# A change to a kernel

A Trainium2 kernel in Tile. Each change is traced through the code before it is run; then its result is given, and at the end why.

## The reference

~~~python
import numpy as np
import jax
import jax.numpy as jnp
def _softmax(x, axis=-1):
    return jax.nn.softmax(x, axis=axis)
def _gelu(x):
    return jax.nn.gelu(x, approximate=True)
def _silu(x):
    return jax.nn.silu(x)
def _sigmoid(x):
    return jax.nn.sigmoid(x)
def _layernorm(x, axis=-1, eps=1e-5):
    m = jnp.mean(x, axis=axis, keepdims=True)
    v = jnp.var(x, axis=axis, keepdims=True)
    return (x - m) / jnp.sqrt(v + eps)
def _scatter_add(tgt, idx, src, axis=0):
    return tgt.at[idx].add(src)
def _segment_sum(src, seg, n):
    return jax.ops.segment_sum(src, seg, n)
kernel_name = 'mk_adj_preln_d2_adj_512_b33270'
def setup_inputs(seed: int = 0):
    np.random.seed(seed)
    _w = jnp.asarray
    def _rec_inputs():
        import jax
        import jax.numpy as jnp
        _gk = jax.random.key(seed)
        x = -0.0005207 + 1.001 * jax.random.normal(jax.random.fold_in(_gk, 1), (4096, 512), jnp.float32)
        _a = jax.random.bernoulli(jax.random.fold_in(_gk, 2), 0.00195312, (4096, 4096))
        _a = jnp.logical_or(_a, jnp.swapaxes(_a, -1, -2))
        _a = jnp.logical_or(_a, jnp.eye(4096, dtype=bool))
        _af = _a.astype(jnp.float32)
        _af = _af * jax.random.uniform(jax.random.fold_in(_gk, 3), (4096, 4096), jnp.float32, 0.05, 1e+09)
        adj = _af
        return x, adj
    x, adj = _rec_inputs()
    def _L0_gnn_setup():
        import jax, jax.numpy as jnp
        import numpy as np
        N, IN_DIM, H, D = (4096, 512, 8, 64)
        NEG = -1000000000.0
        key = jax.random.key(seed)
        k1, k2, k3, k4, k5, k6 = jax.random.split(key, 6)
        data = jax.random.normal(k1, (N, IN_DIM), dtype=jnp.float32)
        r = jax.random.uniform(k2, (N, N), dtype=jnp.float32)
        connectivity = jnp.where(r < 0.05, 0.0, NEG).astype(jnp.float32)
        lim_w = float(np.sqrt(6.0 / (IN_DIM + H * D)))
        W = jax.random.uniform(k3, (H * D, IN_DIM), jnp.float32, -lim_w, lim_w)
        b = jnp.zeros((H * D,), jnp.float32)
        lim_p = float(np.sqrt(6.0 / (H * D + 1)))
        src_proj = jax.random.uniform(k4, (1, H, D), jnp.float32, -lim_p, lim_p)
        trg_proj = jax.random.uniform(k5, (1, H, D), jnp.float32, -lim_p, lim_p)
        return {'data': data, 'connectivity': connectivity, 'W': W, 'b': b, 'src_proj': src_proj, 'trg_proj': trg_proj}
    _L0_gnn_all = _L0_gnn_setup()
    _L0_gnn_in = {k: v for k, v in _L0_gnn_all.items() if k in ('W', 'b', 'src_proj', 'trg_proj', )}
    del _L0_gnn_all
    def _L1_gnn_setup():
        import jax, jax.numpy as jnp
        import numpy as np
        N = 4096
        INPUT_DIM = 512
        KEY_DIM = 64
        OUT_DIM = 512
        N_HEADS = 8
        def _xavier_normal(key, shape, gain):
            fan_in, fan_out = (shape[-2], shape[-1])
            std = gain * (2.0 / (fan_in + fan_out)) ** 0.5
            return jax.random.normal(key, shape, dtype=jnp.float32) * std
        key = jax.random.key(seed)
        kx, ka, kk, kq, kv, ko = jax.random.split(key, 6)
        gain = 2.0 ** 0.5
        node_matrix = jax.random.normal(kx, (N, INPUT_DIM), dtype=jnp.float32)
        adjacency_matrix = jax.random.randint(ka, (N, N), 0, 2).astype(jnp.float32)
        Wks = _xavier_normal(kk, (N_HEADS, INPUT_DIM, KEY_DIM), gain)
        Wqs = _xavier_normal(kq, (N_HEADS, INPUT_DIM, KEY_DIM), gain)
        Wvs = _xavier_normal(kv, (N_HEADS, INPUT_DIM, KEY_DIM), gain)
        Wo = _xavier_normal(ko, (N_HEADS, KEY_DIM, OUT_DIM), gain)
        return {'node_matrix': node_matrix, 'adjacency_matrix': adjacency_matrix, 'Wks': Wks, 'Wqs': Wqs, 'Wvs': Wvs, 'Wo': Wo}
    _L1_gnn_all = _L1_gnn_setup()
    _L1_gnn_in = {k: v for k, v in _L1_gnn_all.items() if k in ('Wks', 'Wqs', 'Wvs', 'Wo', )}
    del _L1_gnn_all
    return {
        "x": x,
        "adj": adj,
        "L0_gnn_W": _L0_gnn_in["W"],
        "L0_gnn_b": _L0_gnn_in["b"],
        "L0_gnn_src_proj": _L0_gnn_in["src_proj"],
        "L0_gnn_trg_proj": _L0_gnn_in["trg_proj"],
        "L1_gnn_Wks": _L1_gnn_in["Wks"],
        "L1_gnn_Wqs": _L1_gnn_in["Wqs"],
        "L1_gnn_Wvs": _L1_gnn_in["Wvs"],
        "L1_gnn_Wo": _L1_gnn_in["Wo"],
    }
def reference(x, adj, L0_gnn_W, L0_gnn_b, L0_gnn_src_proj, L0_gnn_trg_proj, L1_gnn_Wks, L1_gnn_Wqs, L1_gnn_Wvs, L1_gnn_Wo):
    import jax
    import jax.numpy as jnp
    def _L0_gnn_ref(data, connectivity, W, b, src_proj, trg_proj):
        import jax, jax.numpy as jnp
        import numpy as np
        N, IN_DIM, H, D = (4096, 512, 8, 64)
        NEG = -1000000000.0
        data1 = (data @ W.T + b).reshape(N, H, D)
        src = jnp.einsum('nhd,xhd->nh', data1, src_proj)
        trg = jnp.einsum('nhd,xhd->nh', data1, trg_proj)
        e = src.T[:, :, None] + trg.T[:, None, :]
        e = jnp.where(e >= 0, e, 0.01 * e)
        e = e + connectivity[None, :, :]
        scores = jax.nn.softmax(e, axis=-1)
        out = jnp.einsum('hnm,hmd->hnd', scores, data1.transpose(1, 0, 2))
        out = out.transpose(1, 0, 2).reshape(N, H * D)
        return out
    def _L1_gnn_ref(node_matrix, adjacency_matrix, Wks, Wqs, Wvs, Wo):
        import jax, jax.numpy as jnp
        import numpy as np
        N = 4096
        INPUT_DIM = 512
        KEY_DIM = 64
        OUT_DIM = 512
        N_HEADS = 8
        def _xavier_normal(key, shape, gain):
            fan_in, fan_out = (shape[-2], shape[-1])
            std = gain * (2.0 / (fan_in + fan_out)) ** 0.5
            return jax.random.normal(key, shape, dtype=jnp.float32) * std
        n = adjacency_matrix.shape[0]
        adj = jnp.maximum(adjacency_matrix, jnp.eye(n, dtype=adjacency_matrix.dtype))
        keys = jnp.einsum('nj,hjk->hnk', node_matrix, Wks)
        queries = jnp.einsum('nj,hjk->hnk', node_matrix, Wqs)
        values = jnp.einsum('nj,hjk->hnk', node_matrix, Wvs)
        key_dim = Wks.shape[-1]
        atts = jnp.einsum('hqk,hmk->hqm', queries, keys) / key_dim ** 0.5
        atts = atts - 1e+16 * (1.0 - adj)[None, :, :]
        atts = jax.nn.softmax(atts, axis=-1)
        return jnp.einsum('hqm,hmk,hko->qo', atts, values, Wo)
    h = jnp.maximum(_layernorm(x, axis=-1), 0.0)
    x = x + _L0_gnn_ref(h, adj, L0_gnn_W, L0_gnn_b, L0_gnn_src_proj, L0_gnn_trg_proj)
    h = jnp.maximum(_layernorm(x, axis=-1), 0.0)
    x = x + _L1_gnn_ref(h, adj, L1_gnn_Wks, L1_gnn_Wqs, L1_gnn_Wvs, L1_gnn_Wo)
    return x
_drawn_inputs = setup_inputs
def setup_inputs(seed=0):
    import zlib
    import numpy as np
    out = dict(_drawn_inputs(seed))
    spreads = {'L0_gnn_b': (0.0, 0.1)}
    factors = {}
    for name, (base, spread) in spreads.items():
        noise = np.random.default_rng([zlib.crc32(name.encode()), seed]).standard_normal(out[name].shape)
        drawn = base * np.exp(spread * noise) if base else spread * noise
        out[name] = jnp.asarray(drawn.astype(out[name].dtype))
    for name, factor in factors.items():
        out[name] = (out[name] * factor).astype(out[name].dtype)
    return out
~~~

## The kernel

This version passes the check below. Parts that the changes do not touch are left out, as marked.

~~~python
from collections import deque
from contextlib import ExitStack
import concourse.bass as bass
import concourse.tile as tile
from concourse import mybir
from concourse._compat import with_exitstack
from concourse.masks import make_identity
F32 = mybir.dt.float32
F32R = mybir.dt.float32r
BF16 = mybir.dt.bfloat16
I32 = mybir.dt.int32
AF = mybir.ActivationFunctionType
ALU = mybir.AluOpType
AX = mybir.AxisListType
PSUM = bass.MemoryType.PSUM
DRAM = bass.MemoryType.DRAM
P = 128
# ... lines 18 to 27 left out
class Background:
# ... lines 29 to 31 left out
    def add(self, gen):
        self.queue.append(gen)
# ... lines 34 to 41 left out
    def close(self):
        while self.open:
            self.step()
# ... lines 45 to 47 left out
class Later:
# ... lines 49 to 51 left out
    def add(self, lag, fn, *args):
        self.due.append((self.now + lag, fn, args))
        self.due = deque(sorted(self.due, key=lambda d: d[0]))
# ... lines 55 to 59 left out
    def flush(self):
        while self.due:
            _, fn, args = self.due.popleft()
            fn(*args)
# ... lines 64 to 78 left out
):
    nc = tc.nc
    N, DM = x.shape
    H, D = src_proj.shape[1:]
    HD = H * D
    NB = N // P
    KC = DM // P
    HC = HD // P
    W = 512
    RB = W // P
    NW = N // W
    GC = 8
    NG = NB // GC
    RPT = P // H
    assert DM == 512 and HD == 512 and D == 64 and N % 2048 == 0
    const = ctx.enter_context(tc.tile_pool(name="const", bufs=1))
    dram = ctx.enter_context(tc.tile_pool(name="dram", bufs=1, space=DRAM))
    ident = const.tile([P, P], F32, name="ident")
    make_identity(nc, ident)
    identb = const.tile([P, P], BF16, name="identb")
    nc.vector.tensor_copy(identb, ident)
    ones = const.tile([P, P], F32, name="ones")
    nc.gpsimd.memset(ones, 1.0)
    onesb = const.tile([P, P], BF16, name="onesb")
    nc.gpsimd.memset(onesb, 1.0)
    headb = const.tile([P, 32], BF16, name="headb")
# ... lines 105 to 114 stand in the diff
    nc.gpsimd.memset(nbound, -BOUND1)
    d1_d = dram.tile([P, NB, HD], F32, name="d1_d")
    v0_d = dram.tile([HC, P, NB, 2 * D], F32, name="v0_d")
    s_d = dram.tile([NB, P, H], F32, name="s_d")
    t_d = dram.tile([NB * H, P], F32, name="t_d")
    r_d = dram.tile([NB * H, P], F32, name="r_d")
    den_d = dram.tile([2, 4, W], F32, name="den_d")
    rec_d = dram.tile([2, 2, W], F32, name="rec_d")
    x1_d = dram.tile([N, DM], F32, name="x1_d")
    k_d = dram.tile([HC, NG, P, 2, GC // 2, 2 * P], F32, name="k_d")
    v1_d = dram.tile([HC, NG, P, GC, 2 * D], F32, name="v1_d")
    q_d = dram.tile([NW, HC, P, 2, W], F32, name="q_d")
    pen0_d = dram.tile([N // 512, P, 4, W], BF16, name="pen0_d")
    w1_d = dram.tile([3, 2, P, 2, KC, HD // 2], F32, name="w1_d")
    kg_d = dram.tile([P, HC, N], F32, name="kg_d")
    qg_d = dram.tile([P, HC, N], F32, name="qg_d")
    stat = ctx.enter_context(tc.tile_pool(name="stat", bufs=1))
    amax = stat.tile([P, NB], F32, name="amax")
    top = stat.tile([P, NB], F32, name="top")
    kn = stat.tile([P, NW], F32, name="kn")
    qn = stat.tile([P, NW], F32, name="qn")
    flags = stat.tile([P, 2], I32, name="flags")
    mvl = stat.tile([P, RB, 2], F32, name="mvl")
    px = ctx.enter_context(tc.tile_pool(name="mx1", bufs=1))
# ... lines 139 to 152 left out
    def normalizer(pool, xt, mv, rstd):
        nc.vector.reciprocal(rstd, rstd)
# ... lines 155 to 164 left out
    def tops(nb):
        blk = slice(nb * RB, (nb + 1) * RB)
        nc.vector.tensor_scalar(top[:, blk], amax[:, blk], 1.0, -1.0, ALU.max, ALU.add)
# ... lines 168 to 178 left out
    def penalty(diag, dst, sl, m, nb, r):
        rb = nb * RB + r
        if m == nb:
            diag = diag()
            nc.vector.tensor_max(diag, sl[:, bass.ts(r, P)], ident)
            nc.vector.tensor_scalar(diag, diag, 0.0, -1.0, ALU.max, ALU.add)
        nc.vector.tensor_scalar(sl, sl, 0.0, -1.0, ALU.max, ALU.add)
        if m == nb:
            nc.vector.tensor_copy(sl[:, bass.ts(r, P)], diag)
        nc.vector.tensor_scalar(dst, sl, BIG, top[:, rb : rb + 1], ALU.mult, ALU.subtract)
    def features(pc, pwn, pw, pb, pst, psm, prepare=None, logits=None):
# ... lines 190 to 194 left out
        if logits is not None:
            nc.scalar.activation(pw.tile([P, 1], F32, name="first"), eps, AF.Sqrt)
            tp = pst.tile([P, 512], F32, tag="tp", name="warm")
# ... lines 198 to 206 left out
        for kc in range(KC):
            tp = pst.tile([P, 512], F32, tag="tp", name="wtp")
            for c in range(HC):
                nc.tensor.transpose(tp[:, bass.ts(c, P)], wn[:, c, bass.ts(kc, P)], ident)
# ... lines 211 to 219 left out
        def turn(k):
            nb, j = divmod(k, RB)
            tp = pst.tile([P, 512], F32, tag="tp", name="htp")
            hn = hns.pop(k)
            for kc in range(KC):
                nc.tensor.transpose(tp[:, bass.ts(kc, P)], hn[:, bass.ts(kc, P)], ident)
            if j == 0 and nb + 1 < NW:
                load(nb + 1)
            if j == 2 and nb + 1 < NW:
# ... lines 229 to 238 left out
        for k in range(NB + 1):
            if k < NB:
# ... lines 241 to 251 left out
                for n, (a, w) in enumerate(((0, 0), (0, 1), (1, 0))):
# ... lines 253 to 267 left out
    at = [[] for _ in range(NW)]
    def masks(nb, ptp):
# ... lines 270 to 272 left out
        MB = N // 512
        last = None
# ... lines 275 to 284 left out
        for m in range(MB):
            nxt = load(m + 1) if m + 1 < MB else None
            for j in range(4):
                tp = ptp.tile([P, 512], F32, tag="tp", name="atp")
                for r in range(RB):
                    nc.tensor.transpose(tp[:, bass.ts(r, P)], sl[:, r, bass.ts(j, P)], ident)
                if nxt is not None:
                    exps(nxt, j)
                if last is not None:
                    (nc.vector.tensor_copy if len(at[nb]) % 6 == 5 else nc.scalar.copy)(*last)
                    at[nb].append(last[0])
                last = slots0[(nb * NB + 4 * m + j) % (NB + 1)], tp
                yield True
            sl = nxt
        nc.scalar.copy(*last)
        at[nb].append(last[0])
    def first_masks(pool, ptp):
        MB = N // 512
        parts = [pool.tile([P, MB], F32, name=f"mx{r}") for r in range(RB)]
        nmax = pool.tile([P, RB], F32, name="nmax0")
        for r in range(RB):
            for m in range(MB):
                a = slots0[4 * m + r]
                nc.sync.dma_start(a, adj[bass.ts(r, P), bass.ts(m, 512)])
                nc.vector.tensor_reduce(parts[r][:, m : m + 1], a, AX.X, ALU.max)
                yield
            nc.vector.tensor_reduce(amax[:, r : r + 1], parts[r], AX.X, ALU.max)
            nc.vector.tensor_scalar_mul(nmax[:, r : r + 1], amax[:, r : r + 1], -1.0)
        tops(0)
        for m in range(MB):
# ... lines 315 to 319 left out
            for j in range(4):
                tp = ptp.tile([P, 512], F32, tag="tp", name="atp")
                for r in range(RB):
                    nc.tensor.transpose(tp[:, bass.ts(r, P)], slots0[4 * m + r][:, bass.ts(j, P)], ident)
                tps.append(tp)
            for j, tp in enumerate(tps):
                nc.scalar.copy(slots0[4 * m + j], tp)
                at[0].append(slots0[4 * m + j])
# ... lines 328 to 332 left out
    with ExitStack() as s0:
# ... lines 334 to 339 left out
        plg = s0.enter_context(tc.tile_pool(name="p0l", bufs=1, space=PSUM))
# ... lines 341 to 345 left out
        state = {}
        def prepare(wn):
            rows = pc.tile([H, 2, HD], F32, name="rows")
            for s, proj in enumerate((src_proj, trg_proj)):
# ... lines 350 to 352 left out
            own = ident[:H, :H].unsqueeze(2).to_broadcast([H, H, D])
            for s in range(2):
                mine = rows[:, s, :].rearrange("p (h d) -> p h d", d=D)
                nc.vector.tensor_mul(mine, mine, own)
            tp = pst.tile([P, 512], F32, tag="tp", name="rtp")
            for c in range(HC):
                for s in range(2):
                    nc.tensor.transpose(
                        tp[:, (2 * c + s) * H : (2 * c + s + 1) * H], rows[:, s, bass.ts(c, P)], ident[:H, :H]
# ... lines 362 to 364 left out
            tp = pst.tile([P, 512], F32, tag="tp", name="wap")
            for kc in range(KC + 1):
                for c in range(HC):
                    lhsT = wn[:, c, bass.ts(kc, P)] if kc < KC else bcol[:, c : c + 1].to_broadcast([P, P])
# ... lines 369 to 375 left out
            nc.vector.tensor_reduce(
                fold, ident.rearrange("p (k a) -> p a k", a=2 * H), AX.X, ALU.add
            )
        def logits(k, hT):
            nb, j = divmod(k, RB)
            if j == 0:
                state["lp"] = plg.tile([P, W], F32, name="lp")
            lp = state["lp"]
            for kc in range(KC):
                r = 32 * kc
                nc.tensor.matmul(
                    lp[r : r + 32, bass.ts(j, P)], lhsT=wa[:, kc].rearrange("p t a -> p (t a)"),
                    rhs=hT[:, bass.ts(kc, P)], start=True, stop=True, tile_position=(0, r),
                )
            if j == RB - 1:
# ... lines 391 to 396 left out
                nc.vector.tensor_add(
                    logit[:, blk].rearrange("p r s h -> p r (s h)"),
                    lp[:, : RB * 2 * H].rearrange("p (r a) -> p r a", r=RB), ba.unsqueeze(1).to_broadcast([P, RB, 2 * H]),
# ... lines 400 to 403 left out
        def values0(nb, d1):
            blk = slice(nb * RB, (nb + 1) * RB)
            for r in range(RB):
                d1h = d1[:, r, :].rearrange("p (h d) -> p h d", d=D)
                nc.gpsimd.tensor_mul(
                    d1h, d1h, wexp[:, nb * RB + r, :].unsqueeze(2).to_broadcast([P, H, D])
                )
            for c in range(HC):
                nc.sync.dma_start(v0_d[c][:, blk, :], d1[:, :, bass.ts(c, 2 * D)])
        def spreads():
            ext = pc.tile([P, P], F32, name="ext")
            nc.gpsimd.memset(ext, 0.0)
            by_head = trg.rearrange("p rb h -> p h rb")
# ... lines 417 to 419 left out
            tp = pst.tile([P, 512], F32, tag="tp", name="etp")
            nc.tensor.transpose(tp[:, :P], ext, ident)
# ... lines 422 to 424 left out
            nc.vector.tensor_scalar_mul(ediag, ident, ecol)
            tp = pst.tile([P, 512], F32, tag="tp", name="ebp")
# ... lines 427 to 429 left out
            tmax = tb[:, :H].unsqueeze(1).to_broadcast([P, NB, H])
# ... lines 431 to 439 left out
            def rows_to(rows, dst):
                flat = rows.rearrange("p rb h -> p (rb h)")
                for k in range(NB // RPT):
                    tp = pst.tile([P, 512], F32, tag="tp", name="ttp")
                    nc.tensor.transpose(tp[:, :P], flat[:, bass.ts(k, P)], ident)
# ... lines 445 to 464 left out
            nc.sync.dma_start(s_d.rearrange("rb p h -> p rb h"), src)
        bg = Background()
        late = Later()
        bg.add(first_masks(pw, pst))
        bx = Background()
        bx.add(load_amax(1, pmx))
        for nb, j, d1 in features(pc, psl, pw, pb, pst, psm, prepare, logits):
            if j == RB - 1:
                late.add(1, values0, nb, d1)
# ... lines 474 to 478 left out
            late.step()
        late.flush()
# ... lines 481 to 495 left out
    def load_weights(dst, w, kc):
        nc.sync.dma_start(
            dst.rearrange("p (h d) -> p h d", d=D), (wks, wqs, wvs)[w][:, bass.ts(kc, P), :].rearrange("h p d -> p h d")
# ... lines 499 to 515 left out
    def projections(nb, x1t, pw, weights, ph, ptp, between=None, mv=None):
# ... lines 517 to 525 left out
        nc.vector.tensor_scalar(f, amax[:, blk], 1.0, 1.0 / D**0.5, ALU.is_le, ALU.mult)
# ... lines 527 to 531 left out
        for j in range(RB):
            tp = ptp.tile([P, 512], F32, tag="tp", name="h1tp")
            for kc in range(KC):
                nc.tensor.transpose(tp[:, bass.ts(kc, P)], hn[:, bass.ts(kc, P)], ident)
# ... lines 536 to 543 left out
        parts = [(n, a, w, kc) for n, (a, w) in enumerate(((0, 0), (0, 1), (1, 0))) for kc in range(KC)]
        mp = ptp.tile([P, 512], F32, tag="tp", name="mpf")
# ... lines 546 to 550 left out
        for kind in range(2):
            sq = pw.tile([P, HC, W], BF16, name="sq")
            for c in range(HC):
                mp = ptp.tile([P, 512], F32, tag="tp", name="mpk")
                for n, a, w, kc in parts:
# ... lines 556 to 570 left out
                if kind == 0:
                    g, cp = (nb * RB) // GC, ((nb * RB) % GC) // 2
                    kd = k_d[c, g, :, :, cp : cp + RB // 2, :]
                    parts_ = hl.bitcast(F32).rearrange("p t (k n) -> p t k n", n=2 * P)
                    nc.sync.dma_start(kd[:D], parts_[:D])
                    for t in range(2):
                        nc.sync.dma_start(kd[D:, 1 - t], parts_[D:, t])
# ... lines 578 to 582 left out
            np_ = ptp.tile([P, 512], F32, tag="tp", name="mpn")
            for c in range(HC):
                r = 32 * c
                nc.tensor.matmul(
                    np_[r : r + 32, :], lhsT=headb, rhs=sq[:, c, :], start=True, stop=True, tile_position=(0, r)
# ... lines 588 to 594 left out
        for half in range(2):
            for j in range(RB):
                mp = ptp.tile([P, 512], F32, tag="tp", name="mpv")[:, : HD // 2]
                for n, a, w, kc in parts:
# ... lines 599 to 612 left out
    def denominators(pool, dsb, slot):
        nc.sync.dma_start(den_d[slot], dsb[0:P:32, :])
# ... lines 615 to 617 left out
    def reciprocals(pool, dn, slot, rb):
        rc = pool.tile([P, 8], F32, name="rc")
        nc.vector.tensor_add(rc, dn[:, 0, :], dn[:, 1, :])
        nc.vector.reciprocal(rc, rc)
        nc.sync.dma_start(rec_d[slot].rearrange("i (a b) -> (i a) b", b=8), rc)
        for i in range(2):
            nc.sync.dma_start(rb[i * D : (i + 1) * D, :], rec_d[slot][i].partition_broadcast(D))
        return rb
    def layer0():
        with ExitStack() as s:
# ... lines 628 to 631 left out
            pu = s.enter_context(tc.tile_pool(name="f0u", bufs=8))
# ... lines 633 to 638 left out
            po = s.enter_context(tc.tile_pool(name="f0o", bufs=2, space=PSUM))
            pd = s.enter_context(tc.tile_pool(name="f0d", bufs=1, space=PSUM))
            fin = Background()
            pj = Background()
            late = Later()
            def store(nb, c, x1t):
                cols = bass.ts(c, 2 * D)
                nc.sync.dma_start(rows_of(x1_d, nb)[:, :, cols], x1t[:, :, cols])
            def finish_by_rows(osb, dsb, x1t):
                dt = ptp.tile([P, 512], F32, tag="tp", name="dtp")
                for r in range(RB):
                    nc.tensor.transpose(dt[:, bass.ts(r, P)], dsb[:, bass.ts(r, P)], ident)
                tp = ptp.tile([P, 512], F32, tag="tp", name="otp")
                for r in range(RB):
                    nc.tensor.transpose(tp[:, bass.ts(r, P)], osb[:, bass.ts(r, P)], ident)
                rc = pe.tile([P, RB, 2], F32, name="rcr")
                parts = dt.rearrange("p (r k i e) -> p r k i e", r=RB, k=2, i=2)
                nc.vector.tensor_copy(rc, parts[:, :, 0, :, 0])
                nc.vector.tensor_add(rc, rc, parts[:, :, 1, :, 0])
                nc.vector.reciprocal(rc, rc)
                cols = x1t[:, :, bass.ts(HC - 1, 2 * D)]
                o4 = osb.rearrange("p (r i d) -> p r i d", r=RB, i=2)
                nc.vector.tensor_mul(
                    o4, tp.rearrange("p (r i d) -> p r i d", r=RB, i=2), rc.unsqueeze(3).to_broadcast([P, RB, 2, D])
                )
                nc.vector.tensor_add(cols, cols, osb.rearrange("p (r i) -> p r i", r=RB))
                store(NW - 1, HC - 1, x1t)
# ... lines 666 to 670 left out
            def finish(nb, c, osb, dsb, x1t):
                if nb == NW - 1 and c == HC - 1:
                    finish_by_rows(osb, dsb, x1t)
                    return
                dn = denominators(pe, dsb, c % 2)
                yield
                yield
                rec = reciprocals(pe, dn, c % 2, dsb)
                yield
                yield
                nc.vector.tensor_mul(osb, osb, rec)
                yield
                tp = ptp.tile([P, 512], F32, tag="tp", name="otp")
                for r in range(RB):
                    nc.tensor.transpose(tp[:, bass.ts(r, P)], osb[:, bass.ts(r, P)], ident)
                yield True
                cols = x1t[:, :, bass.ts(c, 2 * D)]
                nc.vector.tensor_add(cols, cols, tp.rearrange("p (r i) -> p r i", r=RB))
                if nb == NW - 1:
                    store(nb, c, x1t)
                elif c == HC - 1:
                    nc.sync.dma_start(rows_of(x1_d, nb), x1t)
                    if nb + 1 < NW:
                        pj.add(projections(nb, x1t, pw, lambda k: weights(pwt, k), ph, ptp))
                yield
            def row_factors(nb, c):
                rbt = []
                for i in range(2):
                    t = pr.tile([P, W], F32, name="rbt")
                    nc.sync.dma_start(
                        t.rearrange("p (rb n) -> p rb n", n=P),
                        r_d.rearrange("(rb h) n -> h rb n", h=H)[2 * c + i, nb * RB : (nb + 1) * RB, :]
                        .partition_broadcast(P),
                    )
                    rbt.append(t)
# ... lines 706 to 717 left out
            def values(o, vt, m, ps):
                for i in range(2):
                    nc.tensor.matmul(
                        o[i * D : (i + 1) * D, :], lhsT=vt[:, m % 4, i * D : (i + 1) * D], rhs=ps[i],
                        start=(m == 0), stop=(m == NB - 1),
                    )
            def singles(d, c, m, ps0, ps, last):
                for k in range(2):
                    for i in range(2):
                        r = 64 * k + 32 * i
                        tc.keep_in_program_order(nc.tensor.matmul(
                            d[r : r + 32, :], lhsT=wexp[:, m - 1 + k, 2 * c + i : 2 * c + i + 1].to_broadcast([P, 32]),
                            rhs=(ps0, ps)[k][i], start=False, stop=last, tile_position=(0, r),
                        ))
            def presums(c, m, us, ps0, ps):
                for i in range(2):
                    presum(us[i][1], 2 * c + i, m, ps0[i], ps[i])
            def presum(dst, h, m, p0, p1):
                u = pu.tile([P, W], F32, name="u")
                nc.scalar.mul(u, p0, wratio[:, m // 2, h : h + 1])
                nc.gpsimd.tensor_add(u, u, p1)
                dst.append(u)
            def sums(d, c, us, last):
                for (mm, i), u in us:
                    r = 64 * (mm // 2 % 2) + 32 * i
                    tc.keep_in_program_order(nc.tensor.matmul(
                        d[r : r + 32, :], lhsT=wexp[:, mm, 2 * c + i : 2 * c + i + 1].to_broadcast([P, 32]),
                        rhs=u[0], start=(mm < 4), stop=last, tile_position=(0, r),
                    ))
            def close(nb, c, o, d, x1t):
                osb = pe.tile([P, W], F32, name="osb")
                nc.scalar.copy(osb, o)
                dsb = pe.tile([P, W], F32, name="dsb")
                nc.scalar.copy(dsb, d)
                fin.add(finish(nb, c, osb, dsb, x1t))
            mx = Background()
            pj.add(split_weights(pw))
            pen = Background()
            pen.add(first_penalties(psl))
            rbt = row_factors(0, 0)
            rbp = [to_psum(rbt[0])]
            steps = [(nb, c, m) for nb in range(NW) for c in range(HC) for m in range(NB)]
            ready = deque()
            nxt, us, slow = None, [], False
            for t in range(len(steps) + SKEW):
                if t < len(steps):
# ... lines 764 to 773 left out
                    ready.append((p0, off))
# ... lines 775 to 779 left out
                if m == 0:
                    rb1 = rb1n
                    o = po.tile([P, W], F32, name="o")
# ... lines 783 to 786 left out
                    if c == HC - 1:
                        pj.close()
                if m % 4 == 0:
                    vt = pv.tile([P, 4, 2 * D], F32, name="vt")
# ... lines 791 to 795 left out
                if off:
                    late.add(LATE, values, o, vt, m, ps)
# ... lines 798 to 801 left out
                elif slow or off:
                    late.add(LATE, singles, d, c, m, ps0, ps, False)
                elif False:
                    late.add(1, singles, d, c, m, ps0, ps, False)
                elif nb == NW - 1 and c == HC - 1 and m >= NB - 4:
                    late.add(6, singles, d, c, m, ps0, ps, m == NB - 1)
                else:
                    us += [((m, i), []) for i in range(2)]
                    presums(c, m, us[-2:], ps0, ps)
                if m % 4 == 3:
                    late.add(6, sums, d, c, us, m == NB - 1)
                    us = []
                if m == NB - 1:
                    late.add(6, close, nb, c, o, d, x1t)
                if m % 3 == 0:
                    fin.step()
                if (m % 7 in (0, 2, 5) if nb < NW - 1 else m % 7 in (0, 2, 5)) and (c < HC - 1 or nb == NW - 1):
# ... lines 819 to 821 left out
                if (nb == NW - 1 or nb == NW - 2 and c < 2) and m % 3 == 2:
                    pen.step()
                    if c == 1 and m == NB - 1:
                        pen.close()
                if c == HC - 2 and m == NB - 10:
                    mx.drain()
                    if nb + 1 < NW:
# ... lines 829 to 835 left out
                if m == NB - 1 and c == HC - 1 and 2 <= nb + 2 < NW:
                    mx.add(load_amax(nb + 2, pmx))
                late.step()
            late.flush()
# ... lines 840 to 842 left out
    def layer0_general():
# ... lines 844 to 852 left out
        with ExitStack() as s:
            pk = s.enter_context(tc.tile_pool(name="g0k", bufs=1))
            pa = s.enter_context(tc.tile_pool(name="g0a", bufs=1))
# ... lines 856 to 859 left out
            po = s.enter_context(tc.tile_pool(name="g0o", bufs=2, space=PSUM))
            for g in range(2):
                v = pk.tile([P, NB, HD // 2], F32, name="v")
                nc.sync.dma_start(v, d1_d[:, :, bass.ts(g, HD // 2)])
                with tc.For_i(0, NB, 1) as rb:
                    a = pa.tile([P, N], F32, name="a")
                    nc.sync.dma_start(a, adj[bass.ds(rb * P, P), :])
                    sc = psb.tile([P, 1, H], F32, name="sc")
                    nc.sync.dma_start(sc, s_d[bass.ds(rb, 1), :, :].rearrange("r p h -> p r h"))
                    xt = psb.tile([P, DM // 2], F32, name="xt")
                    nc.sync.dma_start(xt, x[bass.ds(rb * P, P), bass.ts(g, DM // 2)])
                    for h in range(g * H // 2, (g + 1) * H // 2):
# ... lines 872 to 874 left out
                        nc.sync.dma_start(
                            t.rearrange("p (rb n) -> p rb n", n=P),
                            t_d.rearrange("(rb h) n -> h rb n", h=H)[h].partition_broadcast(P),
                        )
                        for f in range(2):
# ... lines 880 to 882 left out
                            nc.vector.tensor_tensor_reduce(
                                out=th, in0=th, in1=a[:, bass.ts(f, HALF)], scale=-1.0, scalar=FMAX,
                                op0=ALU.add, op1=ALU.min, accum_out=nm2[:, f : f + 1],
# ... lines 886 to 891 left out
                        o = po.tile([P, D], F32, name="go")
                        for q in range(N // 512):
                            tr = ptr.tile([P, 512], F32, name="tr")
                            for j in range(4):
                                nc.tensor.transpose(tr[:, bass.ts(j, P)], t[:, bass.ds(q * 512 + j * P, P)], ident)
                            pT = pp.tile([P, 512], F32, name="pT")
                            nc.scalar.copy(pT, tr)
                            for j in range(4):
                                mb = q * 4 + j
                                nc.tensor.matmul(
                                    o, lhsT=pT[:, bass.ts(j, P)], rhs=v[:, mb, bass.ts(h - g * H // 2, D)],
# ... lines 903 to 905 left out
                        nc.vector.tensor_reduce(den, sm2, AX.X, ALU.add)
                        nc.vector.reciprocal(den, den)
                        cols = xt[:, bass.ts(h - g * H // 2, D)]
                        nc.vector.scalar_tensor_tensor(cols, o, den, cols, ALU.mult, ALU.add)
                    nc.sync.dma_start(x1_d[bass.ds(rb * P, P), bass.ts(g, DM // 2)], xt)
            mx = s.enter_context(tc.tile_pool(name="g0mx", bufs=2))
            for nb in range(2, NW):
# ... lines 913 to 919 left out
        with ExitStack() as s:
# ... lines 921 to 924 left out
            for nb in range(NW):
                x1t = x1s[nb % 2]
                nc.sync.dma_start(x1t, rows_of(x1_d, nb))
                if nb == NW - 1:
# ... lines 929 to 938 left out
    l0.close()
    pdm = ctx.enter_context(tc.tile_pool(name="l1d", bufs=1))
    MB = N // 512
# ... lines 942 to 944 left out
    vts = [pdm.tile([P, GC, 2 * D], F32, name=f"vt{k}") for k in range(2)]
    qts = [pdm.tile([P, 2, 2, W], F32R, name=f"qt{k}") for k in range(2)]
    def load_queries(k):
        nb, c = divmod(k, HC)
        for half in range(2):
            nc.sync.dma_start(
                qts[k % 2][half * D : (half + 1) * D].bitcast(F32), q_d[nb, c].rearrange("(i d) t n -> d i t n", i=2)
            )
    def load_group(k):
        c, g = divmod(k % (HC * NG), NG)
        for part in range(2):
            nc.sync.dma_start(
                kts[k % 2][part * D : (part + 1) * D].bitcast(F32),
# ... lines 958 to 960 left out
    with ExitStack() as s:
# ... lines 962 to 967 left out
        def guard():
# ... lines 969 to 974 left out
            nc.vector.tensor_scalar(ok, km, BOUND1 * BOUND1 * D, None, ALU.is_le)
# ... lines 976 to 990 left out
        for _ in projections(NW - 1, x1s[(NW - 1) % 2], pw, fetch, ph, ptp, guard, mvl):
            pass
    def layer1():
        with ExitStack() as s:
# ... lines 995 to 999 left out
            pa = s.enter_context(tc.tile_pool(name="f1at", bufs=1))
            pu = s.enter_context(tc.tile_pool(name="f1u", bufs=8))
            pc = s.enter_context(tc.tile_pool(name="f1c", bufs=1))
            wot = pc.tile([P, 2, HC, DM], F32R, name="wot")
            psc = s.enter_context(tc.tile_pool(name="f1sc", bufs=2, space=PSUM))
            po = s.enter_context(tc.tile_pool(name="f1o", bufs=2, space=PSUM))
            pd = s.enter_context(tc.tile_pool(name="f1dn", bufs=1, space=PSUM))
            ptp = s.enter_context(tc.tile_pool(name="f1tp", bufs=1, space=PSUM))
            bg = Background()
            late = Later()
# ... lines 1010 to 1021 left out
                    nc.scalar.copy(wot[:, 0, c, :], wf)
                    nc.vector.tensor_sub(wot[:, 1, c, :], wf, wot[:, 0, c, :].bitcast(F32))
                    yield
            bg.add(output_weights())
            def penalties(nb):
                dm.append([])
                sbs = {}
                def natural(m, r):
                    if r == 0:
                        sbs[m] = psb.tile([P, RB, 512], BF16, name="sb")
                    sl = psl.tile([P, 512], F32, name="sl1")
                    nc.sync.dma_start(sl, adj[bass.ts(nb * RB + r, P), bass.ts(m, 512)])
                    penalty(
                        lambda: psl.tile([P, P], F32, name="diag", bufs=1), sbs[m][:, r, :], sl, m, nb, r
                    )
                def turned(m, r):
                    if r == 0:
                        dm[nb].append(slots1[(nb * MB + m) % len(slots1)])
                    nc.sync.dma_start(dm[nb][m][:, :, bass.ts(r, P)], sbs[m][:, r, :], transpose=True)
                for m in range(MB):
                    for r in range(RB):
                        natural(m, r)
                        yield
                        turned(m, r)
                        yield
# ... lines 1047 to 1057 stand in the diff
                    return
                dn = denominators(pe, dsb, c % 2)
                yield
                yield
                rec = reciprocals(pe, dn, c % 2, dsb)
                yield
                yield
                nc.vector.tensor_mul(osb, osb, rec)
                yield
                yield
                nc.scalar.copy(att[:, 0, c, :], osb)
                nc.vector.tensor_sub(att[:, 1, c, :], osb, att[:, 0, c, :].bitcast(F32))
                yield
            def output(nb, att):
                for j in range(RB):
                    xt = pe.tile([P, DM], F32, name="xo", bufs=2)
                    nc.sync.dma_start(xt, x1_d[bass.ts(nb * RB + j, P), :])
                    tp = ptp.tile([P, 512], F32, tag="tp", name="wtp1")
                    parts = [(c, a, w) for c in range(HC) for a, w in ((0, 1), (1, 0), (0, 0))]
                    for n, (c, a, w) in enumerate(parts):
                        nc.tensor.matmul(
                            tp, lhsT=att[:, a, c, bass.ts(j, P)], rhs=wot[:, w, c, :],
                            start=(n == 0), stop=(n == len(parts) - 1),
                        )
                    nc.vector.tensor_add(xt, xt, tp)
                    nc.sync.dma_start(out[bass.ts(nb * RB + j, P), :], xt)
                    yield
            def output_last(att, cs, js):
                if "acc" not in state:
                    state["acc"] = [psc.tile([P, 2, W], F32, name="sc1") for _ in range(2)]
                    state["xs"] = [pu.tile([P, 2, W], F32, name="u") for _ in range(2)]
                    for k, t in enumerate(state["xs"]):
                        rows = x1_d[bass.ts((NW - 1) * 2 + k, 2 * P), :]
                        nc.sync.dma_start(t, rows.rearrange("(j p) d -> p j d", p=P))
                for j in js:
                    for c in cs:
                        for n, (a, w) in enumerate(((0, 1), (1, 0), (0, 0))):
                            nc.tensor.matmul(
                                state["acc"][j // 2][:, j % 2, :], lhsT=att[:, a, c, bass.ts(j, P)], rhs=wot[:, w, c, :],
                                start=(n == c == 0), stop=(n == 2 and c == HC - 1),
                            )
                    if HC - 1 in cs:
                        xt = state["xs"][j // 2][:, j % 2, :]
                        nc.vector.tensor_add(xt, xt, state["acc"][j // 2][:, j % 2, :])
                        nc.sync.dma_start(out[bass.ts((NW - 1) * RB + j, P), :], xt)
            NP = NB // 2
            state = {}
            def scores(nb, c, cp):
                kc, kg = nb * HC + c, (nb * HC + c) * NG + cp // (GC // 2)
                l = cp % (GC // 2)
                if cp == 0 and kc > 0:
                    load_queries(kc)
                if l == 0 and kg > 1:
                    load_group(kg)
                qt, kt, vt = qts[kc % 2], kts[kg % 2], vts[kg % 2]
                es = []
                for k in range(2):
                    sc = psc.tile([P, 2, W], F32, name="sc1")
                    for i in range(2):
                        rows = bass.ts(i, D)
                        nc.tensor.matmul(
                            sc[:, i, :], lhsT=kt[rows, i, l, bass.ts(k, P)], rhs=qt[rows, i, 1, :],
                            start=True, stop=False, tile_position=(i * D, 0),
                        )
                    for i in range(2):
                        nc.tensor.matmul(
                            sc[:, i, :], lhsT=kt[:, i, l, bass.ts(k, P)], rhs=qt[:, i, 0, :], start=False, stop=True
                        )
                    e = e_slots[(((nb * HC + c) * NP + cp) * 2 + k) % len(e_slots)]
                    pen = dm[nb][cp // 2][:, 2 * (cp % 2) + k, :]
# ... lines 1128 to 1144 stand in the diff
                    state["att"] = pa.tile([P, 2, HC, W], F32R, name="att")
                state["osb"] = pe.tile([P, W], F32, name="osb1")
                nc.scalar.copy(state["osb"], o)
                if nb == NW - 1 and c == HC - 1:
                    output_last(state["att"], range(HC - 1), range(RB // 2))
            def close(nb, c, d):
                osb = state["osb"]
                dsb = pe.tile([P, W], F32, name="dsb1")
                nc.scalar.copy(dsb, d)
                bg.add(finish(nb, c, osb, dsb, state["att"]))
                if nb == NW - 1 and c == HC - 1:
                    output_last(state["att"], range(HC - 1), range(RB // 2, RB))
                elif c == HC - 1:
                    bg.add(output(nb, state["att"]))
            def values(nb, c, cp, vt, es):
                if cp == 0:
                    state["o"] = po.tile([P, W], F32, name="o1")
                    state["d"] = pd.tile([P, W], F32, name="d1n")
                    state["us"], state["four"] = [], []
                o, d = state["o"], state["d"]
                l = cp % (GC // 2)
                for k in range(2):
                    for i in range(2):
                        nc.tensor.matmul(
                            o[i * D : (i + 1) * D, :], lhsT=vt[:, 2 * l + k, i * D : (i + 1) * D],
                            rhs=es[k][:, i, :],
# ... lines 1171 to 1188 stand in the diff
            for nb in range(NW):
                nxt = penalties(nb + 1) if nb + 1 < NW else None
                for c in range(HC):
                    for cp in range(NP):
                        sc = scores(nb, c, cp)
                        if pending is not None:
                            values(*pending)
                        pending = sc
                        bg.step()
                        late.step()
                        if nxt is not None:
                            next(nxt, None)
                if nxt is not None:
                    for _ in nxt:
                        pass
            values(*pending)
            late.flush()
            bg.drain()
    def layer1_general():
        CH = 1024
        NCH = N // CH
        with ExitStack() as s2:
            pc = s2.enter_context(tc.tile_pool(name="g1c", bufs=1))
            pw = s2.enter_context(tc.tile_pool(name="g1w", bufs=1))
            pb = s2.enter_context(tc.tile_pool(name="g1b", bufs=1))
# ... lines 1214 to 1216 left out
            for k in range(2):
# ... lines 1218 to 1220 left out
                ws.append(wt)
            for nb in range(NW):
# ... lines 1223 to 1226 left out
                for j in range(RB):
                    tp = pst.tile([P, KC, P], F32, name="gtp")
                    hn = hns(j)
                    for kc in range(KC):
                        nc.tensor.transpose(tp[:, kc, :], hn[:, bass.ts(kc, P)], ident)
                    nc.scalar.activation(hT[:, :, bass.ts(j, P)], tp, AF.Relu)
                for c in range(HC):
                    for w, dst, scale in ((ws[0], kg_d, 1.0), (ws[1], qg_d, -1.0 / D**0.5)):
# ... lines 1235 to 1243 left out
        with ExitStack() as s:
# ... lines 1245 to 1247 left out
            psc = s.enter_context(tc.tile_pool(name="g1sc", bufs=2, space=PSUM))
            ptr = s.enter_context(tc.tile_pool(name="g1tr", bufs=2, space=PSUM))
            po = s.enter_context(tc.tile_pool(name="g1o", bufs=2, space=PSUM))
# ... lines 1251 to 1253 left out
            with tc.For_i(0, NB, 1) as rb:
                pen = pk.tile([P, N], F32, name="pen")
                nc.sync.dma_start(pen, adj[bass.ds(rb * P, P), :])
                blk = psb.tile([P, P], F32, name="eblk")
                nc.sync.dma_start(blk, adj[bass.ds(rb * P, P), bass.ds(rb * P, P)])
                nc.vector.tensor_max(blk, blk, ident)
                nc.sync.dma_start(pen_d[:, :], pen)
                nc.sync.dma_start(pen_d[:, bass.ds(rb * P, P)], blk)
                nc.sync.dma_start(pen, pen_d)
                nc.vector.tensor_scalar(pen, pen, 0.0, -1.0, ALU.max, ALU.add)
                nc.vector.tensor_scalar_mul(pen, pen, -BIG)
                qT = psb.tile([P, HC, P], F32, name="qT")
                nc.sync.dma_start(qT, qg_d[:, :, bass.ds(rb * P, P)])
                xt = psb.tile([P, DM], F32, name="gxo")
                nc.sync.dma_start(xt, x1_d[bass.ds(rb * P, P), :])
                att = psb.tile([P, HD], F32, name="gatt")
                for h in range(H):
                    c0, r0 = h // 2, (h % 2) * D
                    if h % 2 == 0:
                        kT = pk.tile([P, N], F32, name="kT")
                        nc.sync.dma_start(kT, kg_d[:, c0, :])
                        vv = [t.rearrange("p r d -> p (r d)").rearrange("p (c d) -> p c d", d=2 * D) for t in x1s]
# ... lines 1276 to 1283 left out
                    for c in range(NCH):
                        sc = psc.tile([P, CH], F32, name="gsc")
                        for j in range(CH // 512):
                            nc.tensor.matmul(
                                sc[:, bass.ts(j, 512)], lhsT=qT[r0 : r0 + D, c0, :],
                                rhs=kT[r0 : r0 + D, bass.ds(c * CH + j * 512, 512)],
                                start=True, stop=True,
                            )
                        nc.vector.tensor_tensor_reduce(
                            out=t[:, bass.ts(c, CH)], in0=sc, in1=pen[:, bass.ts(c, CH)], scale=1.0, scalar=FMAX,
                            op0=ALU.add, op1=ALU.min, accum_out=nm4[:, c : c + 1],
# ... lines 1295 to 1302 left out
                    o = po.tile([P, 512], F32, tag="o", name="go1")
                    for q in range(N // 512):
                        tr = ptr.tile([P, 512], F32, tag="tr", name="gtr")
                        for j in range(4):
                            nc.tensor.transpose(tr[:, bass.ts(j, P)], t[:, bass.ds(q * 512 + j * P, P)], ident)
                        pT = pp.tile([P, 512], F32, name="gpT")
                        nc.scalar.copy(pT, tr)
                        for j in range(4):
                            mb = q * 4 + j
                            nc.tensor.matmul(
                                o[:, :D], lhsT=pT[:, bass.ts(j, P)], rhs=vv[mb // (NB // 2)][:, mb % (NB // 2), bass.ts(h % 2, D)],
# ... lines 1314 to 1316 left out
                    nc.vector.tensor_reduce(den, sm4, AX.X, ALU.add)
                    nc.vector.reciprocal(den, den)
                    nc.vector.tensor_scalar_mul(att[:, bass.ts(h, D)], o[:, :D], den)
                tr = ptr.tile([P, 512], F32, tag="tr", name="gatr")
                for c in range(HC):
                    nc.tensor.transpose(tr[:, bass.ts(c, P)], att[:, bass.ts(c, P)], ident)
                aT = pp.tile([P, HD], F32, name="gaT")
                nc.scalar.copy(aT, tr)
                o = po.tile([P, 512], F32, tag="o", name="goo")
# ... lines 1326 to 1330 left out
                nc.sync.dma_start(out[bass.ds(rb * P, P), :], xt)
# ... lines 1332 to 1341 left out
def kernel(**inputs):
# ... lines 1343 to 1349 left out
    for name in _INS:
        a = _np.ascontiguousarray(inputs[name])
        arrays[f"in_{name}_dram"] = a
        args.append(nc.dram_tensor(f"in_{name}_dram", a.shape, _mybir.dt.from_np(a.dtype), kind="ExternalInput").ap())
    shape = tuple(inputs["x"].shape)
    args.append(nc.dram_tensor("out_0_dram", shape, F32, kind="ExternalOutput").ap())
# ... lines 1356 to 1359 left out
~~~

## The check

Each version is built for the chip and then run in the instruction-level simulator with its race detector on. The run must end, and the outputs must be finite and agree with the reference within bounds. A version can fail by a data race, a semaphore race, a deadlock, NaN or inf, wrong values, a read of memory that it has not written, or a refusal by the build. The simulator fills memory that was never written with NaN and refuses most reads of bytes that still belong to an earlier tile. Tile gives a tile its slot at its first write; tiles of one tag take their slots in the order in which the code first writes them, while other ready work may be reordered; a deadlock over slots is found when the kernel is built.

## Change 1, to the kernel above

~~~diff
--- before.py
+++ after.py
@@ -105,10 +105,6 @@
     nc.gpsimd.memset(headb, 0.0)
     for i in range(2):
         nc.gpsimd.memset(headb[i * D : (i + 1) * D, i * 16 : (i + 1) * 16], 1.0)
-    pick = const.tile([P, P], F32, name="pick")
-    nc.gpsimd.memset(pick, 0.0)
-    for k in range(4):
-        nc.gpsimd.memset(pick[32 * k : 32 * k + 1, (k % 2) * D : (k % 2 + 1) * D], 1.0)
     eps = const.tile([P, 1], F32, name="eps")
     nc.gpsimd.memset(eps, EPS)
     nbound = const.tile([P, 1], F32, name="nbound")
@@ -1047,11 +1043,23 @@
             def finish(nb, c, osb, dsb, att):
                 if nb == NW - 1 and c == HC - 1:
                     tp = ptp.tile([P, 512], F32, tag="tp", name="dtp")
-                    nc.tensor.matmul(tp, lhsT=pick, rhs=dsb, start=True, stop=True)
+                    for j in range(RB):
+                        nc.tensor.transpose(tp[:, bass.ts(j, P)], dsb[:, bass.ts(j, P)], ident)
+                    rc = pe.tile([P, RB, 2], F32, name="rcr")
+                    parts = tp.rearrange("p (r k i e) -> p r k i e", r=RB, k=2, i=2)
+                    nc.vector.tensor_copy(rc, parts[:, :, 0, :, 0])
+                    nc.vector.tensor_add(rc, rc, parts[:, :, 1, :, 0])
+                    nc.vector.reciprocal(rc, rc)
+                    rb = po.tile([P, W], F32, name="o1")
+                    for j in range(RB):
+                        for i in range(2):
+                            nc.tensor.matmul(
+                                rb[i * D : (i + 1) * D, bass.ts(j, P)], lhsT=rc[:, j, i : i + 1].to_broadcast([P, D]),
+                                rhs=ident, start=True, stop=True,
+                            )
                     for j in range(RB):
                         q = bass.ts(j, P)
-                        nc.vector.reciprocal(dsb[:, q], tp[:, q])
-                        nc.vector.tensor_mul(osb[:, q], osb[:, q], dsb[:, q])
+                        nc.vector.tensor_mul(osb[:, q], osb[:, q], rb[:, q])
                         nc.scalar.copy(att[:, 0, c, q], osb[:, q])
                         nc.vector.tensor_sub(att[:, 1, c, q], osb[:, q], att[:, 0, c, q].bitcast(F32))
                         output_last(att, (HC - 1,), (j,))
@@ -1128,17 +1136,19 @@
                     nc.vector.tensor_add(e, sc, pen.unsqueeze(1).to_broadcast([P, 2, W]))
                     nc.scalar.activation(e, e, AF.Exp, bias=nbound)
                     es.append(e)
-                u = pu.tile([P, 2, W], F32, name="u")
-                nc.gpsimd.tensor_add(u, es[0], es[1])
-                es.append(u)
+                if not (nb == NW - 1 and c == HC - 1 and cp == NP - 1):
+                    u = pu.tile([P, 2, W], F32, name="u")
+                    nc.gpsimd.tensor_add(u, es[0], es[1])
+                    es.append(u)
                 return nb, c, cp, vt, es
             def join(eng, a, b):
                 tc.keep_in_program_order(eng.tensor_add(a, a, b))
-            def sums(d, four):
-                for r, u in four:
+            def sums(d, four, first=True, last=True):
+                for k, u in enumerate(four):
+                    r = 32 * k
                     tc.keep_in_program_order(nc.tensor.matmul(
                         d[r : r + 32, :], lhsT=ones[:, :32], rhs=u,
-                        start=True, stop=True, tile_position=(0, r),
+                        start=first, stop=last, tile_position=(0, r),
                     ))
             def evacuate(nb, c, o):
                 if c == 0:
@@ -1171,18 +1181,26 @@
                             start=(cp == 0 and k == 0), stop=(cp == NP - 1 and k == 1),
                         )
                 us = state["us"]
+                heads = lambda t: [t[:, i, :] for i in range(2)]
+                if nb == NW - 1 and c == HC - 1 and cp == NP - 1:
+                    evacuate(nb, c, o)
+                    sums(d, heads(us[12]) + heads(us[14]), False, False)
+                    sums(d, heads(es[0]) + heads(es[1]), False, True)
+                    close(nb, c, d)
+                    return
                 us.append(es[2])
+                last = nb == NW - 1 and c == HC - 1 and cp >= NP // 2
                 if cp % 2 == 1:
                     late.add(2, join, nc.vector, us[-2], us[-1])
-                last = nb == NW - 1 and c == HC - 1 and cp >= NP // 2
                 if cp % 4 == 3:
                     late.add(4, join, nc.vector if last else nc.gpsimd, us[-4], us[-2])
-                if cp % 8 == 7:
-                    late.add(6, join, nc.vector if last else nc.gpsimd, us[-8], us[-4])
-                    state["four"] += [(64 * (cp // 8 % 2) + 32 * i, us[-8][:, i, :]) for i in range(2)]
+                if last and cp == NP - 4:
+                    late.add(2, sums, d, heads(us[0]) + heads(us[8]), True, False)
+                elif cp % 8 == 7:
+                    late.add(6, join, nc.gpsimd, us[-8], us[-4])
+                    state["four"] += heads(us[-8])
                 if cp == NP - 1:
                     late.add(8, sums, d, state["four"])
-                if cp == NP - 1:
                     late.add(1, evacuate, nb, c, o)
                     late.add(8, close, nb, c, d)
             pending = None
~~~

### Trace

1. The diff, hunk by hunk.
 - `pick` ([P, P] F32 in `const`) and its memsets go.
 - `finish`, last head: four transposes of `dsb` into a `tp` bank, a new `rcr` tile [P, 4, 2] in `pe`, and a PSUM tile of tag `o1` filled by eight matmuls against `ident`. `osb` is then multiplied from PSUM.
 - `scores`: no `u` at the last cp of the last head.
 - `sums`: the row is now `32 * k`, and `first`/`last` become start/stop.
 - `values`: an early branch at the last cp, and for the last head a `sums` added at cp == NP - 4. The lag-6 join and the `four` entries are skipped only where `last` and cp == NP - 4 hold.

2. Constants: N = 4096, NB = 32, NP = 16, NW = 8, HC = 4, GC = 8. Each cp covers two key blocks, 256 keys. The last head pair is nb = 7, c = 3.

3. `pick`: its only printed reader was the removed matmul. Printed code holds no other use, and left-out lines are not judged.

4. The new `finish`. Transposing `dsb` by blocks gives `tp[n, j*128 + channel]`. The view `(r k i e)` with k=2, i=2, e=32 splits the channel as 64k + 32i + e. `sums` writes rows 0, 32, 64, 96 for list entries 0 to 3, so `heads(a) + heads(b)` gives (k=0,i=0), (0,1), (1,0), (1,1). The layouts agree. Copy and add each take one PSUM tensor, so the Trainium skill's limit of one PSUM tensor input per VectorE instruction is kept.

5. The matmul into `rb[i*64:(i+1)*64, j*128:...]` sums rc[p, j, i] * ident[p, n] over p, giving rc[n, j, i] on 64 partitions. Contraction is 128 on both sides and all is F32. Does each `start=True` harm its neighbours? It clears bits over bank × quadrant, not data, and nothing accumulates afterwards, so the finished columns stay. The multiply reads `osb` from SBUF and `rb` from PSUM, which is legal.

6. Slots. `o1` has 2 buffers. The last head's `o` is read by `evacuate` before `finish` runs, and the preceding head's was evacuated long before. `psc` gives its two `sc1` slots to `acc` after the final scores are consumed. `rcr` is 32 bytes a partition.

7. The `u` pool, 8 buffers, in the last head. Pair joins release the odd tiles, the lag-4 join releases u2, and the lag-6 join at cp 7 is due at 13. When u14 is first written, the tiles possibly live are u0, u4, u8, u10, u11, u12, u13, u14, at most eight. At cp 15 no u is made, and `output_last` takes two `u` tiles while u12, u14 and perhaps u13 remain. It fits.

8. Now the accumulation order. `late.add(lag, ...)` stores `self.now + lag`, and `late.step()` runs once per cp, after `values`. Let now be T + cp inside `values(cp)`. The list is sorted by due time, so a smaller due is emitted first whatever the unseen body of `step` does between increment and pop; `flush` pops in the same order.

9. First trips of the last head: cp 1 joins u0 += u1, due T+3. cp 3 joins u2 += u3, due T+5, and u0 += u2, due T+7. cp 5 joins u4 += u5, due T+7. cp 7 joins u6 += u7 (T+9), u4 += u6 (T+11), u0 += u4 (T+13). So u0 holds cps 0 to 7 from T+13 on.

10. Second half: cp 9 joins u8 += u9, due T+11. cp 11 joins u10 += u11, due T+13, and `late.add(4, join, nc.vector if last else nc.gpsimd, us[-4], us[-2])`, with twelve entries in `us`, is u8 += u10, due T+15. cp 12 meets `last and cp == NP - 4` and adds `late.add(2, sums, d, heads(us[0]) + heads(us[8]), True, False)`, due T+14.

11. Question: does that `sums` come after all joins that it needs? For u0 it does, 13 < 14. For u8 it does not: 14 < 15. The matmuls on u8 are emitted one step before u8 += u10. Tile's dependencies follow the traced order, so the matmul reads u8 with only cps 8 and 9, and the later join becomes a write after that read. This is ordered access, so no race is reported.

12. Could u10 be added elsewhere? cp 13 joins u12 += u13, due T+15. cp 15 takes `heads(us[12]) + heads(us[14])`, then `heads(es[0]) + heads(es[1])`. These cover cps 12, 13 (if that join was emitted in the step before cp 15), 14 and 15. u10 and u11 enter nothing else. cps 10 and 11, key blocks 20 to 23 or 512 of 4096 keys, are missing from the denominator of heads 6 and 7 for rows 3584 to 4095.

13. PSUM flags for `d`: first `start=True` in each of four quadrants, then `start=False` twice, stop on the last. Each group lies in its own quadrant, so the bits persist. `es` are the F32-side operands that `values` already feeds beside F32 `vt`. No further fault.

14. Size of the error. The reference adds -1e16 * (1 - adj), with adj uniform up to 1e9, so a row's softmax falls entirely on the key of greatest adjacency. `penalty` gives that key 0 relative to `top` and all others an enormous negative number, whose Exp is 0. For rows whose greatest key lies in keys 2560 to 3071, about one in eight of the 512 rows, every summed e is exactly 0. Then `rc` is 0 + 0.

15. `nc.vector.reciprocal(rc, rc)` has no clamp in the printed lines, so these entries are inf. The next matmul multiplies `rc` by `ident`; inf * 0 in the contraction is NaN, so whole column blocks of `rb` become NaN, then `osb`, `att` and `out` rows. With some 64 affected rows among four blocks, practically every block is hit.

16. Weighing. The layouts, slots, flags and operand rules of the new tail hold. The sum taken at T+14 before the join at T+15 is certain on every schedule. It would be wrong values for a spread softmax, but this adjacency makes it a zero denominator, so a non-finite value is expected first. The left-out guard and `BIG` leave little doubt that the fast path runs.

Verdict before the run: it produces NaN or inf (chance of passing: 4 in 100).

### Result

The version produced NaN or inf.

~~~text
NonfiniteError: rcr_38420 has 768 nonfinite elements, 9.375%
~~~

## Trying a fix

Steps 11 and 12 found it: u8 is summed at T+14, before u10 joins at T+15. Step 14's zero sums then make `nc.vector.reciprocal(rc, rc)` write the message's nonfinite elements of `rcr`. The last head's join must fall due before that sum.

~~~diff
--- before.py
+++ after.py
@@ -1194,5 +1194,5 @@
                     late.add(2, join, nc.vector, us[-2], us[-1])
                 if cp % 4 == 3:
-                    late.add(4, join, nc.vector if last else nc.gpsimd, us[-4], us[-2])
+                    late.add(2 if last else 4, join, nc.vector if last else nc.gpsimd, us[-4], us[-2])
                 if last and cp == NP - 4:
                     late.add(2, sums, d, heads(us[0]) + heads(us[8]), True, False)
~~~

At cp 11 the joins u10 += u11 and u8 += u10 both fall due at T+13; the stable sort keeps them in that order, after u8 += u9 at T+11 and before the sum at T+14. No tile is added. The remaining risk is u12 += u13 at T+15: it must be emitted by the step before the last `values`, which the left-out body of `step` decides. A 9.375% share points to two missing cps, so it likely is. Chance of passing: 86 in 100.

The patched version passed the check.

The patched version passes, though it was not run on a chip. With 2 for 4, only the last head's cp 11 join comes earlier, so the fault is cured; two steps of slack go, the early sum stays.

The forecast's "A 9.375% share points to two missing cps" claims too much: one of 16 cps is 6.25% and two are 12.5%, so the share lies midway, and 768 at 9.375% implies 8192 elements where `rcr` has 1024. Its word on `step` guessed at left-out lines.

## Why change 1 failed

The rule comes from the code: the lags set the traced order, and Tile orders a join traced after a matmul's read behind that read. Before the change, `late.add(8, sums, d, state["four"])` at cp 15 fell due at T+23, after the last join at T+21, so every tile was complete. A chip would compute the same incomplete sum (not run), since the matmul really precedes the add.

The trace in hindsight. Steps 8 to 12 decided it by setting T+14 against T+15, and steps 14 and 15 turned the missing keys into a zero denominator.

Step 1 is false: "skipped only where `last` and cp == NP - 4 hold". cp 12 never meets `cp % 8 == 7`; in the last head the cp 15 join is skipped by the early `return`.

Step 12's emission of u12 += u13 before cp 15 rested on the left-out body of `step`, as it admitted. The patched version still rests on it, and its pass bears it out: without u13, rows whose greatest key lies in cp 13 would again sum to zero. Step 16's view of the guard and `BIG` was also a guess; the nonfinite `rcr` shows that the fast path ran. The one-in-eight estimate of step 14 is 12.5% against a reported 9.375%, the same order but no confirmation.

To carry over. When a deferred-work queue feeds a partial sum into an early reduction, compare the due time of the reduction with that of every join into each tile it reads, not only the oldest tile. With a nearly one-hot softmax, a dropped block of keys shows as a zero denominator in the rows whose greatest key lies in that block.
